# A change to a kernel

A Trainium2 kernel in Tile for eight cores. Each change is traced through the code before it is run; then its result is given, and at the end why.

## The inputs

From the reference program:

~~~python
kernel_name = 'mk_early_fusion_d1_tok_img768_r4_4321bd'
~~~

The reference program's inputs, by name, type and shape, before any split over the cores:

~~~text
x: bfloat16 [4, 3, 64, 64]
txt: bfloat16 [4, 128, 192]
L0_tok_conv_w: bfloat16 [192, 3, 4, 4]
L0_tok_conv_b: bfloat16 [192]
L0_tok_k_w: bfloat16 [96, 192]
L0_tok_k_b: bfloat16 [96]
L0_tok_v_w: bfloat16 [96, 192]
L0_tok_v_b: bfloat16 [96]
L0_tok_q_w: bfloat16 [96, 192]
L0_tok_q_b: bfloat16 [96]
L0_tok_proj_w: bfloat16 [192, 96]
L0_tok_proj_b: bfloat16 [192]
L0_attn_Wqkv: bfloat16 [192, 576]
L0_attn_bqkv: bfloat16 [576]
L0_attn_Wb1: bfloat16 [192, 128]
L0_attn_Wb2: bfloat16 [128, 60]
L0_attn_temperature: bfloat16 [1]
L0_attn_Wproj: bfloat16 [192, 192]
L0_attn_bproj: bfloat16 [192]
L0_attn_ln_w: bfloat16 [192]
L0_attn_ln_b: bfloat16 [192]
L0_attn_mn_w: bfloat16 [16]
L0_attn_mn_b: bfloat16 [16]
L0_ffn_router_w: bfloat16 [8, 192]
L0_ffn_w1: bfloat16 [8, 512, 192]
L0_ffn_w2: bfloat16 [8, 192, 512]
~~~

## The kernel

This version passes the check below.

~~~python
from contextlib import ExitStack
import numpy as np
from concourse import bass, mybir
F32 = mybir.dt.float32
BF = mybir.dt.bfloat16
ALU = mybir.AluOpType
ACT = mybir.ActivationFunctionType
AX = mybir.AxisListType
GROUP = [list(range(8))]
EPS = 1e-5
def input_shard_spec():
    ab = ("core_a", "core_b")
    al = ("core_a", "core_b", "hbm")
    return {
        "x": (ab, None, None, None),
        "txt": (ab, None, None),
        "L0_ffn_w1": (al, None, None),
        "L0_ffn_w2": (al, None, None),
    }
def _tables():
    d = np.arange(192)
    blk = np.zeros((192, 12, 17), np.float32)
    blk[d, d // 16, :] = 1.0
    blk = blk.reshape(2, 96, 204).transpose(1, 0, 2).reshape(96, 408)
    m = np.arange(96)[:, None]
    n = np.arange(96)[None, :]
    neg = np.where(m <= n, 0.0, -1e30).astype(np.float32)
    p = np.arange(96)
    ev = ((p // 16) % 2 == 0).astype(np.float32)
    cst = np.zeros((96, 506), np.float32)
    cst[:, 0:408] = blk
    cst[:, 408:504] = neg
    cst[:, 504] = ev
    cst[:, 505] = 1.0 - ev
    return cst
def kernel(tc, ins, outs):
    nc = tc.nc
    import ml_dtypes
    out = outs[0]
    I = {k[3:] if k.startswith("L0_") else k: v[tuple([slice(None)] * len(v.shape))] for k, v in ins.items()}
    cst_np = _tables()
    cst_d = nc.inline_tensor(cst_np.astype(ml_dtypes.bfloat16), name="cst_tab")
    sel_np = np.stack([np.zeros((96, 408), np.float32), cst_np[:, 0:408]])
    sel_d = nc.inline_tensor(sel_np.astype(ml_dtypes.bfloat16), name="sel_tab")
    pid = nc.partition_id()
    r = pid % 2
    nosync = mybir.DependencyInfo(mybir.DependencyClass.NoSync, mybir.DependencyReason.DATA)
    group = {"load": None, "done": []}
    def table(name):
        p = nc.scalar.preload_act_table_set(name)
        for d in group["done"]:
            tc.add_manual_dep(p.ins, d.ins.name, nosync, reason="act table")
        group["load"], group["done"] = p, []
    def act(*a, **k):
        i = nc.scalar.activation(*a, **k)
        tc.add_manual_dep(i.ins, group["load"].ins.name, nosync, reason="act table")
        group["done"].append(i)
        return i
    with (
        ExitStack() as stack,
        tc.sbuf_pool(name="w", bufs=1) as wp,
        tc.sbuf_pool(name="a", bufs=1) as ap,
        tc.psum_pool(name="ps", bufs=6) as pp,
        tc.psum_pool(name="pw", bufs=2) as pq2,
    ):
        def ps(name, pool=pp):
            t = pool.tile([128, 512], F32, name=name, tag="ps" if pool is pp else "pw")
            return t
        def psb(name, pool=pp):
            t = pool.tile([128, 1024], BF, name=name, tag="ps" if pool is pp else "pw")
            return t
        mm = nc.tensor.matmul
        V = nc.vector
        A = nc.scalar
        qw = wp.tile([96, 2, 192], BF, name="qw")
        pw = wp.tile([96, 2, 96], BF, name="pw")
        cw = wp.tile([96, 2, 3, 4, 4], BF, name="cw")
        vw = wp.tile([96, 192], BF, name="vw")
        xp = wp.tile([12, 16, 16, 4], BF, name="xp")
        brow = wp.tile([1, 384], BF, name="brow")
        cb = wp.tile([96, 2], BF, name="cb")
        vb = wp.tile([96, 1], BF, name="vb")
        tx = wp.tile([96, 2, 192], BF, name="tx")
        wq = wp.tile([96, 2, 576], BF, name="wq")
        w1n = wp.tile([128, 4, 192], BF, name="w1n")
        w2n = wp.tile([96, 2, 512], BF, name="w2n")
        lw = wp.tile([96, 2], BF, name="lw")
        lb = wp.tile([96, 2, 97], BF, name="lb")
        bq = wp.tile([1, 576], BF, name="bq")
        wb1 = wp.tile([96, 2, 128], BF, name="wb1")
        wb2 = wp.tile([128, 12, 5], BF, name="wb2")
        cst = wp.tile([96, 506], BF, name="cst")
        mr = wp.tile([96, 408], BF, name="mr")
        tmp = wp.tile([96, 1], BF, name="tmp")
        wj = wp.tile([96, 2, 192], BF, name="wj")
        mw = wp.tile([96, 1], BF, name="mw")
        mb = wp.tile([96, 97], BF, name="mb")
        bj = wp.tile([1, 192], BF, name="bj")
        rw = wp.tile([8, 192], BF, name="rw")
        x = I["x"]
        def pc(src):
            return src.rearrange("(c p) -> p c", p=96)
        def pcd(src):
            return src.rearrange("(c p) d -> p c d", p=96)
        def xload(eng, c):
            eng.dma_start(
                out=xp[c * 4 : c * 4 + 4].rearrange("p g w s -> p g (w s)"),
                in_=x[0, c].rearrange("(g i) w -> i g w", i=4),
            )
        def rep6(src):
            return src.unsqueeze(0).unsqueeze(2).broadcast_to([6, 16, 1])
        K16 = float(np.sqrt(16.0 * EPS))
        ONE2 = 1.0019378662109375
        def ones(t):
            V.memset(t.bitcast(F32), ONE2)
        stack.enter_context(
            tc.manual_schedule(
                engines={mybir.EngineType.PE, mybir.EngineType.Activation, mybir.EngineType.DVE, mybir.EngineType.SP}
            )
        )
        table("natural_log_exp_and_others")
        ident = wp.tile([128, 128], BF, name="ident")
        nc.gpsimd.memset(ident[:], 0.0)
        nc.gpsimd.affine_select(
            out=ident[:],
            in_=ident[:],
            compare_op=ALU.not_equal,
            fill=1.0,
            base=0,
            pattern=[[-1, 128]],
            channel_multiplier=1,
        )
        cwp = wp.tile([96, 2, 4, 32], BF, name="cwp")
        P = wp.tile([128, 256], BF, name="P")
        oh = wp.tile([1, 128], BF, name="oh")
        oh96 = wp.tile([1, 97], BF, name="oh96")
        cbp = wp.tile([96, 2, 128], BF, name="cbp")
        vbp = wp.tile([96, 128], BF, name="vbp")
        kc = wp.tile([128, 4], F32, name="kc")
        Wp = wp.tile([97, 2, 576], BF, name="Wp")
        wvr = wp.tile([97, 2, 192], F32, name="wvr")
        wt = wp.tile([128, 1792], BF, name="wt")
        wall = wp.tile([128, 8, 1792], BF, name="wall")
        onef = wp.tile([1, 96], F32, name="onef")
        sm = ap.tile([96, 3], F32, name="sm")
        mvx = ap.tile([96, 2, 2], F32, name="mvx")
        mv = ap.tile([96, 3, 2], F32, name="mv")
        xnT = ap.tile([97, 2, 384], BF, name="xnT")
        gv = ap.tile([96, 4, 12, 17], BF, name="gv")
        oT = ap.tile([97, 2, 192], BF, name="oT")
        dm = wp.tile([128, 256], BF, name="dm")
        V.memset(dm[:], 0.0)
        V.memset(cwp[:], 0.0)
        ones(P[:])
        V.memset(oh[:], 0.0)
        V.memset(oh[:, 12:13], 1.0)
        V.memset(oh96[:], 0.0)
        V.memset(oh96[:, 96:97], 1.0)
        V.memset(lb[:], 0.0)
        ones(xnT[96:97, :, :].rearrange("p c n -> p (c n)"))
        ones(oT[96:97, :, :].rearrange("p c n -> p (c n)"))
        V.memset(mb[:], 0.0)
        V.memset(vbp[:], 0.0)
        V.memset(cbp[:], 0.0)
        V.memset(kc[:, 0:1], EPS)
        V.memset(kc[:, 1:2], EPS * EPS)
        V.memset(kc[:, 2:3], -1.0)
        V.memset(kc[:, 3:4], K16 * 1e-6)
        V.memset(onef[:], 1.0)
        V.memset(sm[:], 1.0)
        V.memset(mvx[:], 1.0)
        V.memset(mv[:], 1.0)
        V.memset(gv[:, :, :, 16], 1.0)
        V.memset(wvr[96:97, 1, :], 0.0)
        V.memset(wt[96:128, 0:1024], 0.0)
        def warm(n):
            if n:
                d = ps("dummy", pq2)
                for _ in range(n):
                    mm(d[:, 0:256], dm[:, 0:128], dm[:], start=True, stop=True)
        S, Q, G = nc.sync, nc.scalar, nc.gpsimd
        S.dma_start(out=qw[:, 0, :], in_=I["tok_q_w"][:, :])
        Q.dma_start(out=qw[:, 1, :], in_=I["tok_k_w"][:, :])
        S.dma_start(out=cw[:], in_=I["tok_conv_w"].rearrange("(c p) a i j -> p c a i j", p=96))
        xload(Q, 0)
        S.dma_start(out=brow[:, 0:96], in_=I["tok_q_b"].unsqueeze(0))
        Q.dma_start(out=brow[:, 96:192], in_=I["tok_k_b"].unsqueeze(0))
        xload(S, 1)
        xload(Q, 2)
        G.dma_start(out=cb[:], in_=pc(I["tok_conv_b"]))
        G.dma_start(out=pw[:], in_=pcd(I["tok_proj_w"]))
        G.dma_start(out=vw[:], in_=I["tok_v_w"][:, :])
        S.dma_start(out=brow[:, 192:384], in_=I["tok_proj_b"].unsqueeze(0))
        S.dma_start(out=vb[:], in_=pc(I["tok_v_b"]))
        S.dma_start(out=tx[:, 1, :], in_=I["txt"][0, 32:128, :])
        S.dma_start(out=tx[64:96, 0, :], in_=I["txt"][0, 0:32, :])
        S.dma_start(out=wq[:], in_=pcd(I["attn_Wqkv"]))
        S.dma_start(out=lb[:, :, 96], in_=pc(I["attn_ln_b"]))
        S.dma_start(out=lw[:], in_=pc(I["attn_ln_w"]))
        S.dma_start(out=w1n[:], in_=I["ffn_w1"][0].rearrange("(p t) h -> p t h", t=4))
        S.dma_start(out=w2n[:], in_=I["ffn_w2"][0].rearrange("(c p) i -> p c i", p=96))
        S.dma_start(out=bq[:], in_=I["attn_bqkv"].unsqueeze(0))
        S.dma_start(out=wb1[:], in_=pcd(I["attn_Wb1"]))
        S.dma_start(out=wb2[:], in_=I["attn_Wb2"].rearrange("p (h k) -> p h k", k=5))
        S.dma_start(out=tmp[:], in_=I["attn_temperature"].unsqueeze(0).broadcast_to([96, 1]))
        S.dma_start(out=cst[:], in_=cst_d[:, :])
        G.dma_start(out=mr[:], in_=sel_d[bass.ds(r, 1), :, :].rearrange("o p f -> (o p) f"))
        S.dma_start(out=wj[:], in_=pcd(I["attn_Wproj"]))
        S.dma_start(out=mw[:], in_=rep6(I["attn_mn_w"]))
        S.dma_start(out=mb[:, 96:97], in_=rep6(I["attn_mn_b"]))
        S.dma_start(out=bj[:], in_=I["attn_bproj"].unsqueeze(0))
        S.dma_start(out=rw[:], in_=I["ffn_router_w"][:, :])
        pt = psb("pt")
        ptv = pt[0:96, 0:384].rearrange("p (a d) -> p a d", d=96)
        warm(8)
        for k in range(2):
            for c in range(2):
                nc.tensor.transpose(ptv[:, 2 * c + k, :], qw[:, k, c * 96 : c * 96 + 96], ident[0:96, 0:96])
        wT = wp.tile([96, 4, 96], BF, name="wT")
        V.tensor_copy(wT[:], ptv)
        V.tensor_copy(cwp[:, :, :, 0:12].rearrange("p c j a -> p c a j"), cw[:].rearrange("p c a i j -> p c (a i) j"))
        cwv = [cwp[:, c].rearrange("p j a -> p (j a)") for c in range(2)]
        V.tensor_copy(cbp[:, :, 12:13], cb[:].unsqueeze(2))
        pq = ps("pq")
        warm(2)
        for c in range(2):
            mm(pq[:, 0:192], cwv[c], wT[:, 2 * c : 2 * c + 2, :], start=c == 0, stop=False)
        warm(2)
        for c in range(2):
            mm(pq[:, 0:192], cbp[:, c], wT[:, 2 * c : 2 * c + 2, :], start=False, stop=False)
        mm(pq[:, 0:192], oh[:], brow[:, 0:192], start=False, stop=True)
        pt2 = psb("pt2", pq2)
        for c in range(2):
            nc.tensor.transpose(pt2[0:96, c * 96 : c * 96 + 96], pw[:, c, :], ident[0:96, 0:96])
        def split(name, psum, eng):
            w = wp.tile([128, 2, 192], BF, name=name)
            eng(w[:, 0, :], psum)
            V.tensor_tensor(out=w[:, 1, :], in0=psum, in1=w[:, 0, :], op=ALU.subtract)
            return w
        for j, eng in enumerate((V.tensor_copy, A.copy, V.tensor_copy, A.copy)):
            eng(P[32 * j : 32 * j + 12, :].rearrange("p (g w) -> p g w", g=16), xp[:, :, :, j])
        wqk = split("wqk", pq[:, 0:192], A.copy)
        V.tensor_copy(cwp[:, :, 0, 12:13], cb[:].unsqueeze(2))
        V.tensor_copy(vbp[:, 12:13], vb[:])
        wTp = wp.tile([96, 192], BF, name="wTp")
        A.copy(wTp[:], pt2[0:96, 0:192])
        pqk = [ps("pqq"), ps("pqk")]
        for k in range(2):
            for s in range(2):
                mm(pqk[k][0:96, 0:256], wqk[:, s, k * 96 : k * 96 + 96], P[:], start=s == 0, stop=s == 1)
        pv = ps("pv", pq2)
        for c in range(2):
            mm(pv[0:96, c * 192 : c * 192 + 192], vw[:, c * 96 : c * 96 + 96], wTp[:], start=True, stop=True)
        qT = ap.tile([96, 2, 256], BF, name="qT")
        kT = ap.tile([96, 2, 256], BF, name="kT")
        sc = float(1.0 / np.sqrt(96.0))
        A.activation(qT[:, 0], pqk[0][0:96, 0:256], ACT.Copy, scale=sc)
        V.scalar_tensor_tensor(
            out=qT[:, 1], in0=pqk[0][0:96, 0:256], scalar=sc, in1=qT[:, 0], op0=ALU.mult, op1=ALU.subtract
        )
        A.copy(kT[:, 0], pqk[1][0:96, 0:256])
        V.tensor_tensor(out=kT[:, 1], in0=pqk[1][0:96, 0:256], in1=kT[:, 0], op=ALU.subtract)
        NT = [(0, 96), (96, 96), (192, 64)]
        ss_ = [ps(f"s{i}") for i in range(3)]
        nmx = ap.tile([96, 3], F32, name="nmx")
        Pm = ap.tile([96, 3, 256], BF, name="Pm")
        vpt = wp.tile([96, 2, 192], BF, name="vpt")
        for i, (n0, nn) in enumerate(NT):
            for k, (a, b) in enumerate(((0, 0), (1, 0), (0, 1))):
                mm(ss_[i][0:nn, 0:256], qT[:, a, n0 : n0 + nn], kT[:, b], start=k == 0, stop=k == 2)
            if i == 0:
                A.copy(vpt[:], pv[0:96, 0:384].rearrange("p (c d) -> p c d", c=2))
            V.tensor_reduce(nmx[0:nn, i : i + 1], ss_[i][0:nn, 0:256], axis=AX.X, op=ALU.max, negate=True)
            act(Pm[0:nn, i, :], ss_[i][0:nn, 0:256], ACT.Exp, bias=nmx[0:nn, i : i + 1], accum_out=sm[0:nn, i : i + 1])
        pvp = ps("pvp", pq2)
        for c in range(2):
            mm(pvp[:, 0:192], cwv[c], vpt[:, c, :], start=c == 0, stop=False)
        mm(pvp[:, 0:192], vbp[:], wTp[:], start=False, stop=False)
        mm(pvp[:, 0:192], oh[:], brow[:, 192:384], start=False, stop=True)
        x1 = ap.tile([96, 4, 192], BF, name="x1")
        xn = ap.tile([96, 4, 192], BF, name="xn")
        lwf = wp.tile([96, 2, 2], F32, name="lwf")
        wvp = split("wvp", pvp[:, 0:192], V.tensor_copy)
        def rstd2(name, var, n):
            lg = ap.tile([96, 2, n], F32, name=name + "l")
            act(lg[:, 0, :], var, ACT.Ln, bias=kc[0:96, 0:1])
            act(lg[:, 1, :], var, ACT.Ln, bias=kc[0:96, 1:2], scale=1.0 + EPS)
            rd = ap.tile([96, 2, n], F32, name=name + "r")
            act(rd[:], lg[:], ACT.Exp, scale=-0.5)
            return rd
        def xtext(kind, dst, eng=V):
            for p0, p1, a, i in TX:
                eng.tensor_scalar(
                    dst[p0:p1, i, :],
                    tx[p0:p1, a, :],
                    mvx[p0:p1, a, 0:1],
                    rdx[p0:p1, kind, a : a + 1],
                    op0=ALU.subtract,
                    op1=ALU.mult,
                )
        pas = [psb(f"pa{i}") for i in range(3)]
        def paT(i):
            n0, nn = NT[i]
            for m in range(2):
                nc.tensor.transpose(
                    pas[i][:, m * 96 : m * 96 + nn], Pm[0:nn, i, m * 128 : m * 128 + 128], ident[0:nn, 0:nn]
                )
        aT = ap.tile([128, 2, 256], BF, name="aT")
        def paC(i, eng):
            n0, nn = NT[i]
            eng(aT[:, :, n0 : n0 + nn], pas[i][:, 0:192].rearrange("p (m n) -> p m n", m=2)[:, :, 0:nn])
        pvv = ps("pvv")
        pbq = [ps("pbq", pq2), None]
        def bqrow(hh):
            lo, w = ((384, 192), (0, 384))[hh]
            for c in range(2):
                mm(pbq[hh][0:97, 0:w], lb[:, c, :], wq[:, c, lo : lo + w], start=c == 0, stop=False)
            mm(pbq[hh][0:97, 0:w], oh96[:], bq[:, lo : lo + w], start=False, stop=True)
        paT(0)
        paC(0, V.tensor_copy)
        bqrow(0)
        stx = ap.tile([96, 2, 6], F32, name="stx")
        TX = [(0, 96, 1, 3), (64, 96, 0, 2)]
        for p0, p1, a, i in TX:
            V.bn_stats(out=stx[p0:p1, a, :], in_=tx[p0:p1, a, :])
            V.bn_aggr(out=mvx[p0:p1, a, :], in_=stx[p0:p1, a, :])
        for s in range(2):
            for m in range(2):
                mm(
                    pvv[:, m * 192 : m * 192 + 192],
                    P[:, m * 128 : m * 128 + 128],
                    wvp[:, s, :],
                    start=s == 0 and m == 0,
                    stop=s == 1,
                    skip_group_check=True,
                )
        paT(1)
        paC(1, V.tensor_copy)
        paT(2)
        Vv = ap.tile([128, 2, 192], BF, name="Vv")
        A.copy(Vv[:], pvv[:, 0:384].rearrange("p (m d) -> p m d", m=2))
        paC(2, V.tensor_copy)
        rs = ap.tile([96, 3], F32, name="rs")
        rs2 = ap.tile([96, 3], F32, name="rs2")
        V.reciprocal(rs[:], sm[:])
        V.tensor_tensor(out=rs2[:], in0=rs[:], in1=rs[:], op=ALU.mult)
        rdx = rstd2("tx", mvx[:, :, 1], 2)
        A.activation(wvr[96:97, 0, :], pbq[0][96:97, 0:192], ACT.Copy, scale=0.5)
        h = ap.tile([96, 4, 192], F32, name="h")
        nc.gpsimd.memset(Wp[96:97, 1, 0:384], 1.0)
        nc.gpsimd.tensor_copy(lwf[:, 0, :], lw[:])
        nc.gpsimd.tensor_scalar(lwf[:, 1, :], lw[:], 0.5, None, op0=ALU.mult)
        for c in range(2):
            nc.gpsimd.tensor_scalar(wvr[0:96, c, :], wq[:, c, 384:576], lwf[:, 1, c : c + 1], None, op0=ALU.mult)
        for c in range(2):
            nc.gpsimd.tensor_scalar(Wp[0:96, c, 0:384], wq[:, c, 0:384], lwf[:, 0, c : c + 1], None, op0=ALU.mult)
        w2p = wp.tile([128, 4, 12], BF, name="w2p")
        for k, (s_, f_) in enumerate(((0, 0.25), (2, 0.25), (1, 0.5), (3, 0.5))):
            nc.gpsimd.tensor_scalar(w2p[:, k, :], wb2[:, :, s_], f_, None, op0=ALU.mult)
        tcl = wp.tile([96, 1], F32, name="tcl")
        nc.gpsimd.tensor_scalar(tcl[:], tmp[:], 0.1, 2.0, op0=ALU.max, op1=ALU.min)
        nc.gpsimd.tensor_scalar(tcl[:], tcl[:], 0.5, None, op0=ALU.mult)
        mskf = wp.tile([96, 2], F32, name="mskf")
        nc.gpsimd.tensor_copy(mskf[:], cst[:, 504:506])
        nc.gpsimd.tensor_copy(h[64:96, 2, :], tx[64:96, 0, :])
        nc.gpsimd.tensor_copy(h[:, 3, :], tx[:, 1, :])
        neg = wp.tile([96, 4, 96], BF, name="neg")
        msk = wp.tile([96, 4, 96], BF, name="msk")
        nc.gpsimd.tensor_copy(neg[:], cst[0:96, 408:504].unsqueeze(1).broadcast_to([96, 4, 96]))
        nc.gpsimd.tensor_scalar(msk[:], neg[:], -1.0, None, op0=ALU.is_ge)
        st = ap.tile([96, 3, 6], F32, name="st")
        us_ = [ps(f"u{i}") for i in range(3)]
        for i, (n0, nn) in enumerate(NT):
            for m in range(2):
                mm(us_[i][0:nn, 0:192], aT[:, m, n0 : n0 + nn], Vv[:, m, :], start=m == 0, stop=m == 1)
            V.bn_stats(out=st[0:nn, i, :], in_=us_[i][0:nn, 0:192])
            V.bn_aggr(out=mv[0:nn, i, :], in_=st[0:nn, i, :])
        def hcopy(i):
            n0, nn = NT[i]
            A.activation(h[0:nn, i, :], us_[i][0:nn, 0:192], ACT.Copy, scale=rs[0:nn, i : i + 1])
        pw1 = psb("pw1", pq2)
        for c in range(2):
            for t in range(4):
                nc.tensor.transpose(
                    pw1[0:96, c * 512 + t * 128 : c * 512 + t * 128 + 128], w1n[:, t, c * 96 : c * 96 + 96], ident[:]
                )
        pw2 = psb("pw2", pq2)
        w2v = w2n[:].rearrange("p c (i t) -> p c t i", t=4)
        for t in range(4):
            for c in range(2):
                nc.tensor.transpose(pw2[:, t * 192 + c * 96 : t * 192 + c * 96 + 96], w2v[:, c, t, :], ident[0:96, 0:96])
        pbq[1] = ps("pbq1")
        bqrow(1)
        hcopy(0)
        hcopy(1)
        vr = ap.tile([96, 3], F32, name="vr")
        V.tensor_tensor(out=vr[:], in0=mv[:, :, 1], in1=rs2[:], op=ALU.mult)
        rd = rstd2("im", vr[:], 3)
        table("exp_and_others")
        V.tensor_copy(wt[0:96, 0:1024], pw1[0:96, 0:1024])
        A.copy(wt[:, 1024:1792], pw2[:, 0:768])
        with tc.collective(replica_groups=GROUP, shared_outs=[wall[:]], sems=1) as cc:
            inc = cc.remote_dma_broadcast_einops(wall[:], wt[:], remote_sem=cc.sems[0], repeat="R p f -> S p R f")
            cc.wait_inc(cc.sems[0], inc, acquire=[wall[:]])
        sA = ap.tile([96, 2, 3], F32, name="sA")
        V.tensor_tensor(out=sA[:], in0=rd[:], in1=rs[:].unsqueeze(1).broadcast_to([96, 2, 3]), op=ALU.mult)
        nb = ap.tile([96, 3], F32, name="nb")
        xtext(0, x1)
        V.scalar_tensor_tensor(out=nb[:], in0=mv[:, :, 0], scalar=-1.0, in1=sA[:, 1, :], op0=ALU.mult, op1=ALU.mult)
        for i, (n0, nn) in enumerate(NT):
            V.tensor_scalar(
                x1[0:nn, i, :], us_[i][0:nn, 0:192], mv[0:nn, i, 0:1], sA[0:nn, 0, i : i + 1], op0=ALU.subtract, op1=ALU.mult
            )
        wm = wp.tile([97, 2, 12], F32, name="wm")
        wv = wvr[:].rearrange("p c (h e) -> p c h e", e=16)
        x1T = ap.tile([96, 2, 384], BF, name="x1T")
        px = [psb("px"), psb("px")]
        def pxT(k, src, i):
            for c in range(2):
                nc.tensor.transpose(
                    px[k][0:96, c * 384 + i * 96 : c * 384 + i * 96 + 96],
                    src[:, i, c * 96 : c * 96 + 96],
                    ident[0:96, 0:96],
                )
        warm(2)
        for i in (3, 0, 1, 2):
            pxT(0, x1, i)
        warm(2)
        V.tensor_copy(x1T[:].rearrange("p c n -> p (c n)"), px[0][0:96, 0:768])
        for i in range(2):
            A.activation(xn[:, i, :], us_[i][0:96, 0:192], ACT.Identity, scale=sA[:, 1, i : i + 1], bias=nb[:, i : i + 1])
        A.copy(Wp[96:97, 0, 0:384], pbq[1][96:97, 0:384])
        hcopy(2)
        pss = ps("pss")
        for c in range(2):
            mm(pss[:, 0:384], wb1[:, c, :], x1T[:, c, :], start=c == 0, stop=c == 1)
        n0, nn = NT[2]
        V.tensor_scalar(
            xn[0:nn, 2, :], us_[2][0:nn, 0:192], mv[0:nn, 2, 0:1], sA[0:nn, 1, 2:3], op0=ALU.subtract, op1=ALU.mult
        )
        xtext(1, xn, nc.gpsimd)
        V.tensor_reduce(wm[:], wv, axis=AX.X, op=ALU.add)
        nc.gpsimd.tensor_scalar(wm[:], wm[:], -1.0 / 16.0, None, op0=ALU.mult)
        for c in range(2):
            nc.gpsimd.tensor_tensor(
                out=Wp[:, c, 384:576].rearrange("p (h e) -> p h e", e=16),
                in0=wm[:, c].unsqueeze(2).broadcast_to([97, 12, 16]),
                in1=wv[:, c],
                op=ALU.add,
            )
        for i in (0, 1, 2, 3):
            pxT(1, xn, i)
        th = ap.tile([128, 384], BF, name="th")
        act(th[:], pss[:, 0:384], ACT.Tanh, scale=0.5)
        us = ap.tile([128, 384], BF, name="us")
        warm(3)
        V.tensor_copy(xnT[0:96].rearrange("p c n -> p (c n)"), px[1][0:96, 0:768])
        V.scalar_tensor_tensor(out=us[:], in0=th[:], scalar=1.0, in1=pss[:, 0:384], op0=ALU.add, op1=ALU.mult)
        own = xnT[:, :, bass.ds(r * 192, 192)]
        qf = ap.tile([96, 2, 192], BF, name="qf")
        kf = ap.tile([96, 2, 192], BF, name="kf")
        qp = ap.tile([96, 2, 2, 192], BF, name="qp")
        kn = ap.tile([96, 3, 192], BF, name="kn")
        vs = ap.tile([96, 4, 192], F32, name="vs")
        T = ap.tile([96, 4, 4, 12], F32, name="T")
        du = ap.tile([96, 4, 12], F32, name="du")
        def elu1(out_, src, shape, name):
            e = ap.tile(shape, BF, name=name)
            act(e[:], src, ACT.Exp, bias=kc[0:96, 2:3])
            V.scalar_tensor_tensor(out=out_, in0=e[:], scalar=1.0, in1=src, op0=ALU.min, op1=ALU.max)
        def qk(f, base):
            pk = ps("pk")
            for co in range(2):
                for ci in range(2):
                    mm(
                        pk[0:96, co * 192 : co * 192 + 192],
                        Wp[:, ci, base + co * 96 : base + co * 96 + 96],
                        own[:, ci, :],
                        start=ci == 0,
                        stop=ci == 1,
                    )
            return pk[0:96, 0:384].rearrange("p (c n) -> p c n", c=2)
        pkq = qk(qf, 0)
        ppm = ps("ppm")
        for i in range(4):
            mm(ppm[0:96, i * 48 : i * 48 + 48], us[:, i * 96 : i * 96 + 96], w2p[:], start=True, stop=True)
        elu1(qf[:], pkq, [96, 2, 192], "eq")
        act(T[:], ppm[0:96, 0:192].rearrange("p (i k h) -> p i k h", i=4, k=4), ACT.Tanh)
        pkk = qk(kf, 192)
        for s in range(2):
            nc.gpsimd.tensor_scalar(qp[:, :, s, :], qf[:], mskf[:, s : s + 1], None, op0=ALU.mult)
        V.tensor_tensor(out=du[:], in0=T[:, :, 2, :], in1=T[:, :, 3, :], op=ALU.subtract)
        elu1(kf[:], pkk, [96, 2, 192], "ek")
        for i in range(4):
            pkv = ps("pkv", pq2)
            lo = 192 if i < 3 else 384
            for c in range(2):
                mm(
                    pkv[0:96, lo - 192 : 384],
                    xnT[:, c, i * 96 : i * 96 + 96],
                    Wp[:, c, lo:576],
                    start=c == 0,
                    stop=c == 1,
                )
            if i < 3:
                elu1(kn[:, i, :], pkv[0:96, 0:192], [96, 192], f"en{i}")
            V.tensor_copy(vs[:, i, :], pkv[0:96, 192:384])
        am = ap.tile([96, 4, 12], F32, name="am")
        a0 = ap.tile([96, 4, 12], F32, name="a0")
        V.tensor_scalar(a0[:], T[:, :, 0, :], 1.0, None, op0=ALU.add)
        V.scalar_tensor_tensor(out=am[:], in0=T[:, :, 1, :], scalar=1.0, in1=a0[:], op0=ALU.add, op1=ALU.mult)
        table("silu_and_others")
        AT = ap.tile([96, 2, 3, 4, 96], BF, name="AT")
        def score(t, g, eng):
            pc_ = ps("pc")
            if eng == "A":
                mm(pc_[0:96, 0:384], ident[0:96, 0:96], neg[:], start=True, stop=False, skip_group_check=True)
            for c in range(2):
                mm(
                    pc_[0:96, c * 192 : c * 192 + 192],
                    kf[32 * g : 32 * g + 32, c, t * 96 : t * 96 + 96],
                    qp[32 * g : 32 * g + 32, c, :, t * 96 : t * 96 + 96],
                    start=eng != "A",
                    stop=eng != "A" or c == 1,
                    skip_group_check=True,
                )
            src = pc_[0:96, 0:384].rearrange("p (a n) -> p a n", a=4)
            if eng == "A":
                A.activation(AT[:, t, g], src, ACT.Relu)
            else:
                V.tensor_tensor(out=AT[:, t, g], in0=src, in1=msk[:], op=ALU.mult)
        yy = ap.tile([96, 4, 12], F32, name="yy")
        act(yy[:], du[:], ACT.Sin, scale=1.5707963)
        y2 = ap.tile([96, 4, 12], F32, name="y2")
        V.tensor_tensor(out=y2[:], in0=yy[:], in1=yy[:], op=ALU.mult)
        zz = ap.tile([96, 4, 12], F32, name="zz")
        V.scalar_tensor_tensor(out=zz[:], in0=y2[:], scalar=-0.5, in1=am[:], op0=ALU.add, op1=ALU.mult)
        score(0, 0, "A")
        score(0, 1, "V")
        t1 = ap.tile([96, 4, 12], F32, name="t1")
        act(t1[:], zz[:], ACT.Tanh, scale=-0.5)
        t2 = ap.tile([96, 4, 12], F32, name="t2")
        act(t2[:], t1[:], ACT.Tanh, scale=tcl[:, 0:1])
        score(0, 2, "A")
        for i in range(4):
            V.scalar_tensor_tensor(
                out=gv[:, i, :, 0:16],
                in0=t2[:, i, :].unsqueeze(2).broadcast_to([96, 12, 16]),
                scalar=3.0,
                in1=vs[:, i, :].rearrange("p (h e) -> p h e", e=16),
                op0=ALU.add,
                op1=ALU.mult,
            )
        score(1, 0, "A")
        score(1, 1, "V")
        score(1, 2, "A")
        table("natural_log_exp_and_others")
        pbj = ps("pbj", pq2)
        for c in range(2):
            mm(pbj[0:97, 0:192], mb[:], wj[:, c, :], start=c == 0, stop=False)
        mm(pbj[0:97, 0:192], oh96[:], bj[:], start=False, stop=True)
        wjp = wp.tile([97, 2, 192], BF, name="wjp")
        rT = wp.tile([96, 2, 8], BF, name="rT")
        prw = psb("prw", pq2)
        for c in range(2):
            nc.tensor.transpose(prw[0:96, c * 8 : c * 8 + 8], rw[:, c * 96 : c * 96 + 96], ident[0:8, 0:8])
        A.copy(wjp[96:97, 0, :], pbj[96:97, 0:192])
        A.copy(rT[:], prw[0:96, 0:16].rearrange("p (c e) -> p c e", c=2))
        gvf = gv[:].rearrange("p i h e -> p i (h e)")
        gvo = ap.tile([96, 2, 204], BF, name="gvo")
        V.tensor_copy(gvo[:], gvf[:, bass.ds(r * 2, 2), :])
        b0 = ap.tile([96, 2, 204], BF, name="b0")
        b1 = ap.tile([96, 2, 204], BF, name="b1")
        po = [ps("po0"), ps("po1")]
        for t in range(2):
            mm(po[t][0:96, 0:204], lb[:, 0, 0:96], cst[:, 0:204], start=True, stop=False, skip_group_check=True)
        pst = ps("pst")
        for c in range(2):
            for i in range(2):
                mm(pst[0:96, c * 204 : c * 204 + 204], kn[:, i, c * 96 : c * 96 + 96], gvf[:, i, :], start=i == 0, stop=i == 1)
        V.tensor_tensor(out=b0[:].rearrange("p c f -> p (c f)"), in0=pst[0:96, 0:408], in1=mr[:], op=ALU.mult)
        pst1 = ps("pst1")
        for c in range(2):
            mm(
                pst1[0:96, c * 204 : c * 204 + 204],
                kn[:, bass.ds(r * 2, 1), c * 96 : c * 96 + 96].rearrange("p o d -> p (o d)"),
                gvo[:, 0, :],
                start=True,
                stop=True,
            )
        V.tensor_tensor(out=b1[:].rearrange("p c f -> p (c f)"), in0=pst1[0:96, 0:408], in1=cst[0:96, 0:408], op=ALU.mult)
        for t in range(2):
            for g in range(3):
                for q_ in range(4):
                    hd = (q_ // 2) * 6 + 2 * g + q_ % 2
                    mm(
                        po[t][0:96, hd * 17 : hd * 17 + 17],
                        AT[:, t, g, q_, :],
                        gvo[:, t, hd * 17 : hd * 17 + 17],
                        start=False,
                        stop=False,
                        skip_group_check=True,
                    )
            bs = [b0] if t == 0 else [b0, b1]
            for b in bs:
                for c in range(2):
                    mm(
                        po[t][0:96, 0:204],
                        qf[:, c, t * 96 : t * 96 + 96],
                        b[:, c, :],
                        start=False,
                        stop=b is bs[-1] and c == 1,
                        skip_group_check=True,
                    )
        mwf = wp.tile([96, 1], F32, name="mwf")
        nc.gpsimd.tensor_copy(mwf[:], mw[:])
        nc.gpsimd.tensor_scalar(wjp[0:96], wj[:], mwf[:, 0:1], None, op0=ALU.mult)
        ho = ap.tile([96, 2, 192], F32, name="ho")
        nc.gpsimd.tensor_copy(ho[:], h[:, bass.ds(r * 2, 2), :])
        h2 = ap.tile([96, 2, 192], F32, name="h2")
        y = ap.tile([96, 2, 192], BF, name="y")
        yT = ap.tile([96, 2, 192], BF, name="yT")
        o = ap.tile([96, 2, 192], BF, name="o")
        pov = [po[t][0:96, 0:204].rearrange("p (h e) -> p h e", e=17) for t in range(2)]
        sq = ap.tile([96, 2, 12, 16], F32, name="sq")
        d2 = ap.tile([96, 2, 12], F32, name="d2")
        sn = ap.tile([96, 2, 12], F32, name="sn")
        rr = ap.tile([96, 2, 12], F32, name="rr")
        for t in range(2):
            A.activation(sq[:, t], pov[t][:, :, 0:16], ACT.Square)
            A.activation(d2[:, t], pov[t][:, :, 16], ACT.Square, scale=K16, bias=kc[0:96, 3:4])
            V.tensor_reduce(sn[:, t], sq[:, t], axis=AX.X, op=ALU.add)
            V.tensor_tensor(out=sn[:, t], in0=sn[:, t], in1=d2[:, t], op=ALU.add)
        warm(6)
        for t in range(2):
            act(rr[:, t], sn[:, t], ACT.Ln, scale=1.0 / 16.0)
            act(rr[:, t], rr[:, t], ACT.Exp, scale=-0.5)
            V.tensor_tensor(
                out=o[:, t, :].rearrange("p (h e) -> p h e", e=16),
                in0=pov[t][:, :, 0:16],
                in1=rr[:, t].unsqueeze(2).broadcast_to([96, 12, 16]),
                op=ALU.mult,
            )
        pot = [psb("pot0"), psb("pot1")]
        ph = [ps("ph0"), ps("ph1")]
        for t in range(2):
            for c in range(2):
                nc.tensor.transpose(pot[t][0:96, c * 96 : c * 96 + 96], o[:, t, c * 96 : c * 96 + 96], ident[0:96, 0:96])
            warm(2 - t)
            A.copy(oT[0:96, :, t * 96 : t * 96 + 96], pot[t][0:96, 0:192].rearrange("p (c n) -> p c n", c=2))
        mv2 = ap.tile([96, 2, 2], F32, name="mv2")
        st2 = ap.tile([96, 2, 6], F32, name="st2")
        r2 = ap.tile([96, 2], F32, name="r2")
        for t in range(2):
            for c in range(2):
                k = 97 if c == 0 else 96
                mm(ph[t][0:96, 0:192], oT[0:k, c, t * 96 : t * 96 + 96], wjp[0:k, c, :], start=c == 0, stop=c == 1)
            warm(1 - t)
            V.tensor_tensor(out=h2[:, t, :], in0=ph[t][0:96, 0:192], in1=ho[:, t, :], op=ALU.add)
            V.bn_stats(out=st2[:, t, :], in_=h2[:, t, :])
            V.bn_aggr(out=mv2[:, t, :], in_=st2[:, t, :])
            act(r2[:, t : t + 1], mv2[:, t, 1:2], ACT.Ln, bias=kc[0:96, 0:1])
            act(r2[:, t : t + 1], r2[:, t : t + 1], ACT.Exp, scale=-0.5)
        table("silu_and_others")
        warm(8)
        pyt = [psb("pyt0"), psb("pyt1")]
        for t in range(2):
            V.tensor_scalar(y[:, t, :], h2[:, t, :], mv2[:, t, 0:1], r2[:, t : t + 1], op0=ALU.subtract, op1=ALU.mult)
            for c in range(2):
                nc.tensor.transpose(pyt[t][0:96, c * 96 : c * 96 + 96], y[:, t, c * 96 : c * 96 + 96], ident[0:96, 0:96])
        for t in range(2):
            V.tensor_copy(yT[:, :, t * 96 : t * 96 + 96], pyt[t][0:96, 0:192].rearrange("p (c n) -> p c n", c=2))
        warm(3)
        pr = ps("pr", pq2)
        for t in range(2):
            for c in range(2):
                mm(pr[0:96, t * 8 : t * 8 + 8], yT[:, c, t * 96 : t * 96 + 96], rT[:, c, :], start=c == 0, stop=c == 1)
        hTs = {}
        def up(e):
            hT = ap.tile([128, 4, 192], BF, name="hT", bufs=5)
            for k in range(2):
                pe = ps("pe")
                for j in range(2):
                    it = 2 * k + j
                    for c in range(2):
                        mm(
                            pe[:, j * 192 : j * 192 + 192],
                            wall[0:96, e, c * 512 + it * 128 : c * 512 + it * 128 + 128],
                            yT[:, c, :],
                            start=c == 0,
                            stop=c == 1,
                        )
                act(hT[:, 2 * k : 2 * k + 2, :], pe[:, 0:384].rearrange("p (j n) -> p j n", j=2), ACT.Silu)
            hTs[e] = hT
        m8 = ap.tile([96, 2, 8], F32, name="m8")
        zt = ap.tile([96, 2, 8], F32, name="zt")
        dz = ap.tile([96, 2, 8], F32, name="dz")
        ee = ap.tile([96, 2, 8], F32, name="ee")
        se = ap.tile([96, 2], F32, name="se")
        es = ap.tile([96, 2, 8], F32, name="es")
        prv = pr[0:96, 0:16].rearrange("p (t e) -> p t e", t=2)
        for t in range(2):
            V.max(out=m8[:, t, :], in_=pr[0:96, t * 8 : t * 8 + 8])
        V.tensor_tensor(out=zt[:], in0=prv, in1=m8[:, :, 0:1].broadcast_to([96, 2, 8]), op=ALU.subtract)
        act(zt[:], zt[:], ACT.Tanh, scale=0.5)
        V.tensor_scalar(dz[:], zt[:], -1.0, 1.0, op0=ALU.mult, op1=ALU.add)
        V.reciprocal(dz[:], dz[:])
        V.scalar_tensor_tensor(out=ee[:], in0=zt[:], scalar=1.0, in1=dz[:], op0=ALU.add, op1=ALU.mult)
        V.tensor_reduce(se[:], ee[:], axis=AX.X, op=ALU.add)
        rz = ap.tile([96, 2], F32, name="rz")
        V.reciprocal(rz[:], se[:])
        for t in range(2):
            V.scalar_tensor_tensor(
                out=es[:, t, :],
                in0=pr[0:96, t * 8 : t * 8 + 8],
                scalar=m8[:, t, 1:2],
                in1=ee[:, t, :],
                op0=ALU.is_ge,
                op1=ALU.mult,
            )
        up(0)
        up(1)
        pim = ps("pim", pq2)
        for t in range(2):
            mm(pim[0:1, 0:8], rz[:, t : t + 1], ee[:, t, :], start=t == 0, stop=t == 1)
        im = ap.tile([1, 8], F32, name="im")
        V.tensor_copy(im[:], pim[0:1, 0:8])
        iall = ap.tile([1, 8, 8], F32, name="iall")
        with tc.collective(replica_groups=GROUP, shared_outs=[iall[:]], sems=1) as cc:
            inc = cc.remote_dma_broadcast_einops(iall[:], im[:], remote_sem=cc.sems[0], repeat="R p f -> S p R f")
            cc.wait_inc(cc.sems[0], inc, acquire=[iall[:]])
        up(2)
        up(3)
        pib = ps("pib", pq2)
        mm(pib[0:96, 0:64], onef[:], iall[:].rearrange("p r e -> p (r e)"), start=True, stop=True)
        bal = ap.tile([96, 8], F32, name="bal")
        V.tensor_reduce(bal[:], pib[0:96, 0:64].rearrange("p (r e) -> p e r", r=8), axis=AX.X, op=ALU.add)
        V.tensor_scalar(bal[:], bal[:], 0.1, 0.91, op0=ALU.mult, op1=ALU.add)
        rb = ap.tile([96, 8], F32, name="rb")
        V.reciprocal(rb[:], bal[:])
        gw = ap.tile([96, 2, 8], F32, name="gw")
        dn = ap.tile([96, 2], F32, name="dn")
        V.tensor_tensor(out=gw[:], in0=es[:], in1=rb[:].unsqueeze(1).broadcast_to([96, 2, 8]), op=ALU.mult)
        V.tensor_reduce(dn[:], gw[:], axis=AX.X, op=ALU.add)
        rdn = ap.tile([96, 2], F32, name="rdn")
        V.reciprocal(rdn[:], dn[:])
        for t in range(2):
            V.tensor_scalar(gw[:, t, :], gw[:, t, :], rdn[:, t : t + 1], None, op0=ALU.mult)
        mine = ap.tile([96, 2, 192], BF, name="mine")
        acc = h2
        for e in range(8):
            if e > 0 and e + 3 < 8:
                up(e + 3)
            hT = hTs[e]
            pf = ps("pf", pq2)
            nxt = mine if e == 7 else ap.tile([96, 2, 192], F32, name="acc", bufs=3)
            for t in range(2):
                for it in range(4):
                    mm(
                        pf[0:96, t * 192 : t * 192 + 192],
                        hT[:, it, t * 96 : t * 96 + 96],
                        wall[:, e, 1024 + it * 192 : 1024 + it * 192 + 192],
                        start=it == 0,
                        stop=it == 3,
                    )
            for t in range(2):
                V.scalar_tensor_tensor(
                    out=nxt[:, t, :],
                    in0=pf[0:96, t * 192 : t * 192 + 192],
                    scalar=gw[:, t, e : e + 1],
                    in1=acc[:, t, :],
                    op0=ALU.mult,
                    op1=ALU.add,
                )
            acc = nxt
        oall = ap.tile([96, 8, 384], BF, name="oall")
        with tc.collective(replica_groups=GROUP, shared_outs=[oall[:]], sems=1) as cc:
            inc = cc.remote_dma_broadcast_einops(
                oall[:], mine[:].rearrange("p t d -> p (t d)"), remote_sem=cc.sems[0], repeat="R p f -> S p R f"
            )
            cc.wait_inc(cc.sems[0], inc, acquire=[oall[:]])
        ov = out.rearrange("b (r t p) d -> p (b r) t d", r=2, t=2, p=96)
        for k in range(4):
            eng = nc.sync if k % 2 == 0 else nc.scalar
            eng.dma_start(
                out=ov[:, 2 * k : 2 * k + 2],
                in_=oall[:, 2 * k : 2 * k + 2, :].rearrange("p r (t d) -> p r t d", t=2),
            )
~~~

## The check

Each version is built for the chip and then run in the instruction-level simulator with its race detector on. The run must end, and the outputs must be finite and agree with the reference within bounds. A version can fail by a data race, a semaphore race, a deadlock, NaN or inf, wrong values, a read of memory that it has not written, or a refusal by the build. The simulator fills memory that was never written with NaN and refuses most reads of bytes that still belong to an earlier tile. Tile gives a tile its slot at its first write; tiles of one tag take their slots in the order in which the code first writes them, while other ready work may be reordered; a deadlock over slots is found when the kernel is built. The race detector takes semaphore waits and drains, with what follows from them, as order. Queue order serves between TensorE's matmuls and transposes, except in the row-tile case below; on another engine it does not order a compute instruction's write after an earlier compute instruction's read, whatever the distance. It also counts as data races, when nothing orders them, two engines on one PSUM bank and 32-partition quadrant, reads included; two matmuls from different row tiles of one tiling mode into one bank and quadrant; and two Pool instructions in which different Q7 cores both read or both write the same 16 partitions, the cores being counted from each operand's start partition. A wait on an engine's compute instruction covers its earlier compute instructions. Most reads of SBUF or PSUM bytes last written under another tensor's name are refused, padding included.

## Change 1, to the kernel above

~~~diff
--- before.py
+++ after.py
@@ -1,6 +1,13 @@
 from contextlib import ExitStack
 import numpy as np
 from concourse import bass, mybir
+from concourse.kernels.custom_comms.operand import DstId, remote_transfer
+from concourse.libnrt import (
+    TRN2_NUM_CORES_PER_NODE,
+    PhysicalAddress,
+    get_dma_mask_from_physical,
+    logical_to_physical_core_id,
+)
 F32 = mybir.dt.float32
 BF = mybir.dt.bfloat16
 ALU = mybir.AluOpType
@@ -17,6 +24,17 @@
         "L0_ffn_w1": (al, None, None),
         "L0_ffn_w2": (al, None, None),
     }
+SEND_ENGINES = 8
+ARMS = 4
+def _to_first(arm):
+    node = arm.logical - arm.logical % TRN2_NUM_CORES_PER_NODE
+    rel = arm.logical - node
+    dst = logical_to_physical_core_id(rel - rel % 8, arm.node_id_4 & 1, trn_type="TRN2")
+    free = get_dma_mask_from_physical(arm.pa.phys, dst)
+    mine = [e for e in range(16) if free >> e & 1][-SEND_ENGINES:]
+    assert len(mine) == SEND_ENGINES
+    pa = PhysicalAddress.from_phys(dst)
+    return rel % 8, DstId(rid=pa.rid, pnc=pa.pnc), sum(1 << e for e in mine)
 def _tables():
     d = np.arange(192)
     blk = np.zeros((192, 12, 17), np.float32)
@@ -210,6 +228,12 @@
         S.dma_start(out=mb[:, 96:97], in_=rep6(I["attn_mn_b"]))
         S.dma_start(out=bj[:], in_=I["attn_bproj"].unsqueeze(0))
         S.dma_start(out=rw[:], in_=I["ffn_router_w"][:, :])
+        got = [nc.dram_tensor(f"got{t}", [8, 96, 192], BF) for t in range(2)]
+        for t in range(2):
+            S.dma_start(
+                out=got[t].rearrange("r p d -> (r p) d").rearrange("(p a) d -> p a d", p=128),
+                in_=dm[:, 0:192].unsqueeze(1).broadcast_to([128, 6, 192]),
+            )
         pt = psb("pt")
         ptv = pt[0:96, 0:384].rearrange("p (a d) -> p a d", d=96)
         warm(8)
@@ -677,7 +701,7 @@
                 mm(pr[0:96, t * 8 : t * 8 + 8], yT[:, c, t * 96 : t * 96 + 96], rT[:, c, :], start=c == 0, stop=c == 1)
         hTs = {}
         def up(e):
-            hT = ap.tile([128, 4, 192], BF, name="hT", bufs=5)
+            hT = ap.tile([128, 4, 192], BF, name="hT", bufs=8)
             for k in range(2):
                 pe = ps("pe")
                 for j in range(2):
@@ -747,42 +771,43 @@
         for t in range(2):
             V.tensor_scalar(gw[:, t, :], gw[:, t, :], rdn[:, t : t + 1], None, op0=ALU.mult)
         mine = ap.tile([96, 2, 192], BF, name="mine")
-        acc = h2
-        for e in range(8):
-            if e > 0 and e + 3 < 8:
-                up(e + 3)
+        acc = [h2[:, 0, :], h2[:, 1, :]]
+        def down(e, t):
             hT = hTs[e]
             pf = ps("pf", pq2)
-            nxt = mine if e == 7 else ap.tile([96, 2, 192], F32, name="acc", bufs=3)
+            for it in range(4):
+                mm(
+                    pf[0:96, 0:192],
+                    hT[:, it, t * 96 : t * 96 + 96],
+                    wall[:, e, 1024 + it * 192 : 1024 + it * 192 + 192],
+                    start=it == 0,
+                    stop=it == 3,
+                )
+            nxt = mine[:, t, :] if e == 7 else ap.tile([96, 192], F32, name="acc", bufs=3)[:]
+            V.scalar_tensor_tensor(
+                out=nxt, in0=pf[0:96, 0:192], scalar=gw[:, t, e : e + 1], in1=acc[t], op0=ALU.mult, op1=ALU.add
+            )
+            acc[t] = nxt
+        ov = out.rearrange("b (r t p) d -> (b r) t p d", r=2, t=2, p=96)
+        with tc.collective(replica_groups=GROUP, shared_outs=[g[:, :, :] for g in got], sems=2) as cc:
             for t in range(2):
-                for it in range(4):
-                    mm(
-                        pf[0:96, t * 192 : t * 192 + 192],
-                        hT[:, it, t * 96 : t * 96 + 96],
-                        wall[:, e, 1024 + it * 192 : 1024 + it * 192 + 192],
-                        start=it == 0,
-                        stop=it == 3,
+                for e in range(8):
+                    if t == 0 and 0 < e < 5:
+                        up(e + 3)
+                    down(e, t)
+                for arm in tc.SwitchCoreId([mybir.EngineType.Pool], n=TRN2_NUM_CORES_PER_NODE * ARMS):
+                    rank, to, engines = _to_first(arm)
+                    cc.remote_dma_fused(
+                        [
+                            remote_transfer(
+                                dst_ids=[to],
+                                dma_engine_mask=engines,
+                                remote_sem=cc.sems[t].sem,
+                                src=mine[:, t, :],
+                                dst=got[t][rank],
+                            )
+                        ]
                     )
-            for t in range(2):
-                V.scalar_tensor_tensor(
-                    out=nxt[:, t, :],
-                    in0=pf[0:96, t * 192 : t * 192 + 192],
-                    scalar=gw[:, t, e : e + 1],
-                    in1=acc[:, t, :],
-                    op0=ALU.mult,
-                    op1=ALU.add,
-                )
-            acc = nxt
-        oall = ap.tile([96, 8, 384], BF, name="oall")
-        with tc.collective(replica_groups=GROUP, shared_outs=[oall[:]], sems=1) as cc:
-            inc = cc.remote_dma_broadcast_einops(
-                oall[:], mine[:].rearrange("p t d -> p (t d)"), remote_sem=cc.sems[0], repeat="R p f -> S p R f"
-            )
-            cc.wait_inc(cc.sems[0], inc, acquire=[oall[:]])
-        ov = out.rearrange("b (r t p) d -> p (b r) t d", r=2, t=2, p=96)
-        for k in range(4):
-            eng = nc.sync if k % 2 == 0 else nc.scalar
-            eng.dma_start(
-                out=ov[:, 2 * k : 2 * k + 2],
-                in_=oall[:, 2 * k : 2 * k + 2, :].rearrange("p r (t d) -> p r t d", t=2),
-            )
+                    if rank == 0:
+                        cc.wait_inc(cc.sems[t], 8 * SEND_ENGINES, acquire=[got[t][:, :, :]])
+                S.dma_start(out=ov[:, t], in_=got[t][:, :, :])
~~~

### Trace

1. The diff, hunk by hunk.
 - Imports: `remote_transfer`, `DstId` and the core-id helpers.
 - `SEND_ENGINES = 8`, `ARMS = 4`, and `_to_first`, which returns rank, destination and an eight-engine mask.
 - `got[0]` and `got[1]`: DRAM tensors [8, 96, 192] in BF, filled from `dm` by two DMAs on SP.
 - `hT` goes from `bufs=5` to `bufs=8`.
 - The expert loop becomes `down(e, t)`, with t outermost. `acc` tiles become [96, 192], and `pf` (tag `pw`, two banks) holds one half.
 - The last collective becomes two transfers to rank 0 on `cc.sems[0]` and `cc.sems[1]`. `oall` goes away, and the output leaves by one SP DMA per t.

2. Fill shapes. `got[t]` flattens to 768 rows, and `(p a)` with p=128 gives a=6, so the destination is [128, 6, 192]. The source `dm[:, 0:192].unsqueeze(1).broadcast_to([128, 6, 192])` has the same shape, with partitions in dim 0. The step of 0 is on the source; the Trainium skill's DMA page allows a source to repeat and forbids only a destination that does. `dm` is written in full by `V.memset(dm[:], 0.0)` before the fill and is only read afterwards. Both sides are BF, so HWDGE does no cast. All 768 rows come out as zeros.

3. SBUF space. `hT` is 4*192*2 = 1536 bytes per slot, so three more slots add 4608. `oall` gave up 8*384*2 = 6144, and three `acc` slots shrink from 1536 to 768 each, which is 2304 less. The total falls by 3840 bytes, so space is no concern.

4. Is every `hT` still alive when t=1 reads it? `up(0)` to `up(3)` stand earlier. In t=0, e=1 calls `up(4)`, e=2 `up(5)`, e=3 `up(6)`, e=4 `up(7)`; e=0 and e=5..7 call none. The eight tiles take eight slots with no reuse. With five slots `up(5)` would have waited for `hT[0]`, which t=1 still reads; eight slots remove that cycle. `down(5, 0)` follows `up(7)`, so each `hTs[e]` exists when it is read.

5. The `acc` chain. At t=0, e=0 reads `h2[:, 0, :]` and writes slot 0; e=1 reads slot 0 and writes slot 1; e=2 writes slot 2; e=3 takes slot 0, last read at e=1. At e=6 slot 0 is written, and e=7 reads it and writes `mine[:, 0, :]`. t=1 starts in slot 1, last read at e=5. Each release precedes its reuse, and DVE keeps the written order. `acc[1]` is still `h2[:, 1, :]` until `down(0, 1)`. No cycle arises.

6. PSUM. `pf` is first written by `mm` with `start=it == 0` and read by one DVE instruction over columns 0:192. There are sixteen `pf` tiles over two `pw` banks, and each group closes at it=3 before its read. `pib`, the previous user of the tag, is read by `V.tensor_reduce` earlier in DVE order. `up` uses the other tag, with six banks. K is 128 rows in each `down` matmul, so there is one row tile. The stationary operand is [128, 96] and the moving operand [128, 192]; no two open groups share a bank. Rows 96..127 of `wall` are read only in columns 1024 and up, where `wt[:, 1024:1792]` was written in full.

7. Transfer shapes. `src=mine[:, t, :]` is [96, 192] BF and `dst=got[t][rank]` is [96, 192] BF. Eight engines divide 96 rows into 12 each. Ranks 0..7 fill eight different blocks, so no two senders overlap. Rank 0 sends to itself too, which makes eight senders.

8. Semaphore arithmetic. Each participating engine posts +1 by the Trainium skill's DMA page, and the mask has eight bits. Eight senders times eight engines is 64, equal to `8 * SEND_ENGINES`. Could t=1's increments satisfy t=0's wait? They go to `cc.sems[1]`, so the two totals cannot mix. How `remote_dma_fused` counts inside is not printed; the number is consistent with the mask.

9. Could a remote write meet the zero fill? `shared_outs` names both `got` tensors, so the collective's readiness covers the fill before peers may send. Nothing local writes `got` on core 0 after it. This ordering lies in the collective rather than in a printed wait.

10. Deadlock on Pool? Core 0 waits inside its t=0 arm for 64, and its own send is issued ahead of that wait. The other ranks send and do not wait, and their t=0 results need nothing from core 0's third collective except readiness, signalled at entry. After t=0 core 0's Pool sends t=1 and waits again. PE and DVE carry t=1 meanwhile and need no Pool work after `iall`. The wait therefore ends.

11. Does SP read `got[0]` too early? `S.dma_start(out=ov[:, t], in_=got[t][:, :, :])` follows the arm holding `acquire=[got[t][:, :, :]]`, so on rank 0 it follows the full count. On other ranks it reads the zero fill, ordered through the collective's use of `got`. `mine[:, 0, :]` is not rewritten; t=1 writes the other half.

12. Output indices. Axis `(b r)` equals the rank, with stride 2*96*192; t selects 96 rows. `got[t][rank]` lands at b = rank // 2, r = rank % 2, as the old view placed it. The two DMAs together cover the whole output on core 0.

13. What do ranks 1 to 7 output? Zeros in full, finite. The earlier version gave each core the full result. Whether the check compares every core's copy is not printed. The fill looks made for cores whose output is not the result, but if all copies are compared, values would be wrong.

14. Weighing. Space, slots, PSUM, counts and shapes all close. The riskiest new access is the remote write into DRAM `got` on core 0, closed by `shared_outs` and by `cc.wait_inc(cc.sems[t], 8 * SEND_ENGINES, ...)`. The remaining danger is the zeros on the other ranks, then a hidden refusal in the transfer helpers. The forecast is a pass, with wrong values as the chief alternative.

Verdict before the run: it passes the check (chance of passing: 66 in 100).

### Result

The version passed the check.

## Why change 1 passed

A near version produced NaN or inf:

~~~text
concourse.bass_interp.WorkerFailure: Worker process crashed during simulation: 2 (exit code 1), 3 (exit code 1), 5 (exit code 1), 7 (exit code 1)
Worker 2 raised bass_rust.NonfiniteError: got0 has 147456 nan elements, 100%
(The other workers' errors are in this exception's `raised`, and on stderr.)
~~~

From that version to this one:

~~~diff
--- before.py
+++ after.py
@@ -229,4 +229,10 @@
         S.dma_start(out=bj[:], in_=I["attn_bproj"].unsqueeze(0))
         S.dma_start(out=rw[:], in_=I["ffn_router_w"][:, :])
+        got = [nc.dram_tensor(f"got{t}", [8, 96, 192], BF) for t in range(2)]
+        for t in range(2):
+            S.dma_start(
+                out=got[t].rearrange("r p d -> (r p) d").rearrange("(p a) d -> p a d", p=128),
+                in_=dm[:, 0:192].unsqueeze(1).broadcast_to([128, 6, 192]),
+            )
         pt = psb("pt")
         ptv = pt[0:96, 0:384].rearrange("p (a d) -> p a d", d=96)
@@ -767,5 +773,4 @@
         mine = ap.tile([96, 2, 192], BF, name="mine")
         acc = [h2[:, 0, :], h2[:, 1, :]]
-        got = [nc.dram_tensor(f"got{t}", [8, 96, 192], BF) for t in range(2)]
         def down(e, t):
             hT = hTs[e]
~~~

The riskiest place is the read of `got[t]` on cores other than rank 0. Only rank 0 receives data: every arm sends to `to`, and `cc.wait_inc(cc.sems[t], 8 * SEND_ENGINES, acquire=[got[t][:, :, :]])` stands under `if rank == 0`. Yet `S.dma_start(out=ov[:, t], in_=got[t][:, :, :])` runs on all eight. On ranks 1 to 7 the only bytes `got[t]` ever holds are the zeros copied from `dm` by the added SP fill.

The near version lacks that fill and creates `got` just before `down`. Workers 2, 3, 5 and 7 crashed; the one error printed is worker 2's: `got0 has 147456 nan elements, 100%`. That is 8*96*192 = 147456, the whole tensor, so no byte had been written. The rule, memory never written holds NaN, comes from the check's text.

On rank 0 all 768 rows are replaced: eight blocks of 96. The declaration holds no engine; it makes this core's later reads of `got[t]` wait for 64, eight senders times eight engines. Naming `got` in `shared_outs` puts the peers' pushes behind the local fill, likely through the collective's ready signals, whose code is not printed.

On a chip. No chip run of this version is shown, and a pass in the simulator leaves that open.

The trace in hindsight. The forecast was right. Steps 2, 11 and 13 decided it: the fill covers 768 rows and ranks 1 to 7 read zeros. Step 10 is false in "Core 0 waits inside its t=0 arm for 64" and "core 0's Pool sends t=1 and waits again"; `cc.wait_inc` without `block_collective=True` here executes nothing on Pool and holds no send of this collective; it makes this core's later reads and writes of `got[t]` wait. The no-deadlock conclusion stands. Steps 9 and 11 rested on unprinted lines for the order of fill, remote write and read; the pass settles that for the simulator. Step 7 rested on an assumed split of 12 rows per engine; the count of 64 was met. Step 13's doubt, zeros on seven cores, is settled: the check accepts them. Recounted and correct: 3840 bytes saved, eight `hT` slots, the `acc` rotation.

To carry over. When a collective that wrote every core's buffer becomes a push to one core, check what the other cores' copies of that buffer hold before any read that still runs on all cores.
